# A change to a kernel

A Trainium2 kernel in raw Bass. Each change is traced through the code before it is run; then its result is given, and at the end why.

## The inputs

The reference program's inputs, by name, type and shape:

~~~text
x: float32 [12500, 64]
src: int32 [200000]
dst: int32 [200000]
edge_attr_64: float32 [200000, 64]
edge_weight1: float32 [200000, 1]
L0_gnn_We1: float32 [64, 64]
L0_gnn_be1: float32 [64]
L0_gnn_We2: float32 [64, 64]
L0_gnn_be2: float32 [64]
L0_gnn_Wn1: float32 [128, 128]
L0_gnn_bn1: float32 [128]
L0_gnn_Wn2: float32 [128, 64]
L0_gnn_bn2: float32 [64]
L0_gnn_Ws1: float32 [64, 64]
L0_gnn_bs1: float32 [64]
L0_gnn_Ws2: float32 [64, 64]
L0_gnn_bs2: float32 [64]
~~~

## The kernel

This version passes the check below. Parts that the changes do not touch are left out, as marked.

~~~python
from contextlib import ExitStack
import numpy as np
import concourse.bass as bass
from concourse import mybir
from concourse.alu_op_type import AluOpType as ALU
F32 = mybir.dt.float32
BF16 = mybir.dt.bfloat16
I32 = mybir.dt.int32
U8 = mybir.dt.uint8
ACT = mybir.ActivationFunctionType
AX_X = mybir.AxisListType.X
LN2 = float(np.log(2.0))
P = 128
PAIR = 2 * P
QUAD = 2 * PAIR
HALF = 64
W = 46
RING = 4
ARING = 16
EPS = 1e-5
SHARES = 2
# ... lines 22 to 27 left out
ROWS_TURN = (12, 8, 12, 12, 8, 12, 12, 8, 12, 12, 8, 12)
HAND = 8
ROWS_FIRST = tuple(sum(ROWS_TURN[:n]) for n in range(len(ROWS_TURN)))
# ... lines 31 to 34 left out
def steps(eng, first, last, peel, unroll, body, tail=0):
# ... lines 36 to 50 left out
def gnn_layer(nc, x, src, dst, edge_attr, dist, We1, be1, We2, be2, Wn1, bn1, Wn2, bn2,
              Ws1, bs1, Ws2, bs2, out):
    N, D = x.shape
    E = src.shape[0]
    F = 2 * D
    assert D == 64 and F == P and N > P
    PB = 125
    GN = 4 * PB
# ... lines 59 to 65 stand in the diff
    SB += SB % 2
    NQ = -(-E // QUAD)
    FULL = E // QUAD
    REM = E - FULL * QUAD
    REMP = REM - PAIR
    assert FULL == NQ - 1 and REMP > 0 and PAIR % REMP == 0 and REMP % 64 == 0
    NT = 4 * NQ
    RG = -(-NQ // P)
    RL = NQ - (RG - 1) * P
    assert RG > 1 and RL > 1
    ROW_QUADS = [ROWS0 + ROWS_EVERY * i for i in range(ROWS_N)]
# ... lines 77 to 91 stand in the diff
        return P if g < RG - 1 else RL
    with ExitStack() as ctx:
        ctx.enter_context(nc.allow_non_contiguous_dma(reason="small tables"))
        def sb(name, shape, dt=F32):
            return ctx.enter_context(nc.sbuf_tensor(name, shape, dt))
# ... lines 97 to 99 left out
        b_tab = nc.dram_tensor("b_tab", (N, F), F32, kind="Internal").ap()
# ... lines 101 to 115 left out
        ws1 = sb("ws1", [P, D])
# ... lines 117 to 120 left out
        ws2d = sb("ws2d", [P, 2, D])
# ... lines 122 to 124 left out
        bs1c = sb("bs1c", [P, 1])
# ... lines 126 to 131 left out
        rows_d = sb("rows_d", [P, RG, QUAD])
        rel_u8 = sb("rel_u8", [P, RG, QUAD], U8)
        dmin = sb("dmin", [P, RG, 2])
# ... lines 135 to 140 stand in the diff
        w_all = sb("w_all", [1, NQ * 2], I32)
        wb_all = sb("wb_all", [1, NQ * 2], I32)
        srcT = sb("srcT", [P, NT], I32)
# ... lines 144 to 148 left out
        acc = sb("acc", [P, SB * P])
        xs = sb("xs", [P, NB, D])
# ... lines 151 to 153 left out
        share = sb("share", [P, SHARES, 4, F])
# ... lines 155 to 169 left out
        dst_i = rows_d[:, :, :].rearrange("p g e -> p (g e)")[:, 0:NT].bitcast(I32)
        row_at = rows_i[0:1, :, :, :].rearrange("p a g e -> p (a g e)")[:, 0:ROWS_N * P]
        gen_flat = sb("gen_flat", [P, 10 * P])
# ... lines 173 to 181 stand in the diff
        ps_xe, ps_s = ps[:, 4, :], ps[:, 7, :]
        ps_hg = [ps[:, 6, :], ps[:, 5, :]]
        ps_t = [ps[:, 4, 0:2 * PB], ps[:, 5, 0:2 * PB]]
        ps_sh = [ps[0:PB, 0:2, 0:2 * F], ps[0:PB, 2:4, 0:2 * F]]
        ps_iota = ps_s[:, 3 * P:3 * P + W]
        ps_lt = ps[:, 0:2, 3 * P:3 * P + PB]
# ... lines 188 to 195 stand in the diff
        ld_soon = sem("ld_soon")
        ld_dst, ld_dist, ld_wn, ld_w, ld_bd, ld_b = (sem(n) for n in (
            "ld_dst", "ld_dist", "ld_wn", "ld_w", "ld_bd", "ld_b"))
# ... lines 199 to 206 left out
        sh_st = [sem(f"sh_st{k}") for k in range(SHARES)]
        xg_b, lt_mm, lt_e, ls_mm, ls_b = (sem(n) for n in ("xg_b", "lt_mm", "lt_e", "ls_mm", "ls_b"))
        s_ea = {k: sem(f"s_ea{k}") for k in range(0, RING, 2)}
        s_ga = [sem(f"s_ga{k}") for k in range(ARING)]
        s_bw = {k: sem(f"s_bw{k}") for k in range(0, BRING, 2)}
        s_rel = {k: sem(f"s_rel{k}") for k in range(0, RING, 2)}
        xe_t, xe_e, oht_b, oh_b, z_mm, z_abs, z_exp, z_ln, hid_b, hg_mm, gc_b, msg_b, sc_mm, flushed = (
# ... lines 214 to 222 left out
        x_sum, x_two, xc_ready = sem("x_sum"), sem("x_two"), sem("xc_ready")
        h_mm, h_abs, h_relu, h_exp, h_ln, h_b, y_mm, y_add, y_sq, y_sum, y_out, s_out = (sem(n) for n in (
            "h_mm", "h_abs", "h_relu", "h_exp", "h_ln", "h_b", "y_mm", "y_add", "y_sq", "y_sum", "y_out", "s_out"))
        v_eps, v_ln, r_exp, r_sq, r_cor, r_ready = (sem(n) for n in ("v_eps", "v_ln", "r_exp", "r_sq", "r_cor", "r_ready"))
        block = ctx.enter_context(nc.Block())
        def row(v):
            return v.rearrange("(a f) -> a f", a=1)
        def col(v):
            return v.rearrange("(f a) -> f a", a=1)
# ... lines 232 to 237 stand in the diff
        def _(sp):
            def load_tail(t, to, done):
                sp.dma_start(to[0:RL - 1, RG - 1, :],
# ... lines 241 to 274 left out
            def load_bw(q, v, firsts):
                if reached(q, BRING):
                    sp.wait_ge(z_mm, q - (BRING - 2))
                for n, first in enumerate(firsts):
                    sp.dma_start(bw[n % 2 * HALF:n % 2 * HALF + W, v + n // 2, :].bitcast(U8),
                                 b_bytes[bass.ds(first, W * F * 4)].rearrange("(r b) -> r b", b=F * 4)).then_inc(s_bw[v], 16)
            def load_rows(q):
# ... lines 282 to 289 left out
                first, n = ROWS_FIRST[turn], ROWS_TURN[turn]
# ... lines 291 to 296 left out
            def hand_rows(q):
                i, off = divmod(q - (ROWS0 - 4), ROWS_EVERY)
                if 0 <= i < ROWS_N and off == 0:
                    quad = ROW_QUADS[i]
                    sp.wait_ge(s_stage[i % 2], P * 16 * (i // 2 + 1))
                    sp.wait_ge(xe_t, quad - (ARING - 1))
                    sp.dma_start(ga[:, quad % ARING, 1, 1, :], stage[:, i % 2, :]).then_inc(handed, 16)
# ... lines 304 to 309 stand in the diff
            load_x(0)
            for q in range(0, RING, 2):
                load_ea(q, q)
# ... lines 313 to 317 left out
            def store_share(g, slot):
                if isinstance(g, int) and g < SHARES:
                    sp.wait_ge(sh_act, g + 1)
# ... lines 321 to 326 stand in the diff
                sp.wait_ge(sh_st[slot], half * 16 + 16)
            for g in range(SHARES):
                store_share(g, g)
# ... lines 330 to 334 left out
            def fast_step(q, v):
                if v % 2:
                    return
                u = v % RING
                n = 1 if isinstance(q, int) and q == NQ - 1 else 2
                if v % 4 == 0:
                    m = min(4, NQ - q)
                    _, starts[0:2 * m] = nc.values_load_multi_w_load_instructions(
                        wb_all[0:1, bass.ds(q * 2, 2 * m)], engines=(mybir.EngineType.SP,), min_val=0, max_val=(N - W) * F * 4,
                        skip_runtime_bounds_check_because=IN_RANGE)
                firsts = starts[v % 4 * 2:v % 4 * 2 + 2 * n]
                load_rel(q, u)
                load_bw(q, v, firsts)
                if reached(q, RING):
                    load_ea(q, u)
                load_rows(q)
                hand_rows(q)
# ... lines 352 to 360 left out
            def store(g):
                sp.wait_ge(y_out, g + 1)
                rows = out[bass.ds(g * GN, GN), :].rearrange("(p b) d -> p (b d)", b=4)
                sp.dma_start(rows, xs[0:PB, bass.ds(g * 4, 4), :].rearrange("p b d -> p (b d)")).then_inc(s_out, 16)
# ... lines 365 to 373 left out
            with sp.Else():
                sp.sem_inc(handed, (ROWS0 - ARING) // HAND * 16)
# ... lines 376 to 382 left out
                for q in range(BRING, NQ):
                    if q in X_STEP:
                        load_x(X_STEP[q])
                    stored, made, node = (q - 12) // 4, (q - 7) // 4, (q - (ahead + STEPS - 1)) // STEPS
                    if q % 4 == 0 and 1 <= stored < NG:
                        share_stored(stored // 2, stored % 2)
                    fast_step(q, q % BRING)
                    if q % 4 == 3 and SHARES <= made < NG:
# ... lines 391 to 399 stand in the diff
            pool.wait_ge(consts, 1)
            pool.affine_select(out=ident[:, :], in_=ident[:, :], compare_op=ALU.not_equal, fill=1.0,
# ... lines 402 to 410 left out
            def fast_step(q):
                if q == 0:
                    pool.wait_ge(ld_soon, 16)
                if q == SOON:
                    pool.wait_ge(row_e, 1)
                if q >= P and q % P == 0:
                    pool.wait_ge(row_e, 2 * RG + q // P + 1)
                if q >= ARING:
                    pool.wait_ge(xe_t, q - (ARING - 1))
                to, idx, done = ga[:, q % ARING], srcT[:, 4 * q:4 * q + 4], s_ga[q % ARING]
                if q in ROW_QUADS:
                    gather(to, idx, 0, done)
                    gather(to, idx, 1, done)
                    gather(to, idx, 2, done, 32)
                else:
                    gather_rows(to, idx, done)
# ... lines 427 to 445 left out
        def _(pe):
            pe.wait_ge(consts, 2)
            def transpose_rows(k, g, n):
                rows = rows_of(g)
                if n >= 2:
                    pe.wait_ge(row_e, n - 1)
                for t in range(4):
                    first = (t // 2) * PAIR + t % 2
                    mm = pe.transpose(ps[:, 6 + n % 2, t * P:t * P + rows],
                                      rows_f[k][0:rows, g, first:first + PAIR - 1:2], ident[0:rows, 0:rows])
                mm.then_inc(row_t, 1)
            def turn(g):
                pe.wait_ge(ld_x[0], 16)
                for h in range(2):
                    mm = pe.transpose(ps_t[g % 2][:, h * PB:(h + 1) * PB],
                                      xs[0:PB, 4 * g + 2 * h:4 * g + 2 * h + 2, :].rearrange("p c d -> p (c d)"),
                                      ident[0:PB, 0:PB])
                mm.then_inc(t_mm, 1)
            def shares(g):
                pe.wait_ge(t_e, g + 1)
                for h in range(2):
                    for c in range(2):
                        half = slice(c * D, (c + 1) * D)
                        mm = pe.matmul(ps_sh[g % 2][:, c, h * F:(h + 1) * F], xT[half, g % 2, h, :], wn1[half, 1, :],
                                       start=True, stop=True)
                mm.then_inc(sh_mm, 1)
# ... lines 472 to 474 left out
            pe.transpose(ps[0:1, 5, 0:P], spanmax[:, 0:1], ident[:, :]).then_inc(span_t, 1)
# ... lines 476 to 500 left out
            for hg in ps_hg:
                mm = pe.matmul(hg, ident[:, :], bsum[:, :, :, :].rearrange("p h k d -> p (h k d)"), start=True, stop=True)
# ... lines 503 to 505 left out
            def transposes(q, v):
# ... lines 507 to 509 left out
                if v % HAND == 0 and reached(q, ARING):
                    pe.wait_ge(handed, q * (16 // HAND) - (16 // HAND * ARING - 16))
# ... lines 512 to 515 left out
                for j in range(2):
                    mm = pe.transpose(ps_xe[:, PAIR + j * P:PAIR + (j + 1) * P],
                                      ga[:, v, j, :, :].rearrange("p k d -> p (k d)"), ident[:, :])
                mm.then_inc(xe_t, 1)
            def gates_in(u, slot):
                for j in range(2):
                    half = slice(j * D, (j + 1) * D)
                    for k in range(2):
                        mm = pe.matmul(ps[k * D:(k + 1) * D, 2 * (u % 2) + j, PAIR:PAIR + P], we1[half, :],
                                       xe[half, slot, 0, k * P:(k + 1) * P], start=True, stop=True)
                return mm
            def share_turn(s):
                pe.wait_ge(xg_b, s)
                for h in range(2):
                    mm = pe.transpose(ps_lt[:, h, :], xg[0:PB, 2 * h:2 * h + 2, :].rearrange("p c d -> p (c d)"),
                                      ident[0:PB, 0:PB])
                mm.then_inc(lt_mm, 4)
            def share_half(s, h):
                pe.wait_ge(lt_e, s - (2 * h + 1))
                for c in range(2):
                    half = slice(c * D, (c + 1) * D)
                    mm = pe.matmul(ps_lsh[:, c, :], xT[half, 0, h, :], wn1[half, 1, :], start=True, stop=True,
                                   skip_group_check=True)
                mm.then_inc(ls_mm, 2)
# ... lines 540 to 544 left out
            def front(q, v, node=None, share_off=None):
                u, b = v % RING, v % BRING
                pe.wait_ge(xe_e, q + 1)
                if reached(q, 2):
                    pe.wait_ge(hid_b, q - 1)
                pe.wait_ge(oht_b, q + 1)
                pe.wait_ge(s_bw[b - b % 2], per_ring(q, b, BRING, 64) - (32 if isinstance(q, int) and q == NQ - 1 else 0))
                for end in range(2):
                    for k in range(2):
                        half = slice(k * D, (k + 1) * D)
                        near = slice(k * HALF, k * HALF + W)
                        weights, rows = (wn1[half, 0, :], xe[half, u, 1, :]) if end == 0 else (bw[near, b, :], ohT[near, u % 2, :])
                        pe.matmul(ps[:, 2 * (u % 2) + k, 0:PAIR], weights, rows,
                                  start=(end == 0), stop=(end == 1), skip_group_check=True)
                if node is not None:
                    node_step(q, *node)
                if share_off is not None:
                    share_step(q, share_off)
                gates_in(u, u).then_inc(z_mm, 1)
            def mid(q, u, hg):
                pe.wait_ge(hid_b, q + 1)
                pe.wait_ge(filled, q + 1)
                for t in range(4):
                    pe.matmul(hg[:, t * D:(t + 1) * D], hid[:, u % 2, t * P:(t + 1) * P], wn2[:, :],
                              start=False, stop=False, skip_group_check=True)
                gates = hg[:, PAIR:2 * PAIR].rearrange("p (k j d) -> p k j d", k=2, j=2)
                for j in range(2):
                    mm = pe.matmul(gates[:, :, j, :], hid[:, u % 2, QUAD + j * P:QUAD + (j + 1) * P],
                                   we2[:, :].rearrange("p (k d) -> p k d", k=2),
                                   start=False, stop=(j == 1), skip_group_check=True)
                mm.then_inc(hg_mm, 1)
            def back(q, u, sums=ps_s):
                pe.wait_ge(oh_b, q + 1 if isinstance(q, int) and q == NQ - 1 else q + 2)
                pe.wait_ge(msg_b, q + 1)
                if reached(q, 1) and sums is ps_s:
                    pe.wait_ge(flushed, q)
                for j in range(2):
                    for k in range(2):
                        mm = pe.matmul(sums[k * D:(k + 1) * D, 0:W], msg[:, u % 2, 2 * k + j, :],
                                       oh[:, u, 2 * k + j, :], start=(j == 0), stop=(j == 1))
                mm.then_inc(sc_mm, 1)
            def node_hidden(g, hidden_units=ps_h):
                sums = acc[:, bass.ds(g * GN, GN)].rearrange("f (p b) -> f b p", b=4)
                for h in range(2):
                    for c in range(2):
                        mm = pe.matmul(hidden_units[:, c, :], ws1d[:, h, :, :].rearrange("f i d -> f (i d)"), sums[:, 2 * h + c, :],
                                       start=(h == 0), stop=(h == 1), skip_group_check=True)
                mm.then_inc(h_mm, 1)
            def node_out(g, y=ps_y):
                pe.wait_ge(h_b, g + 1)
                if reached(g, 1):
                    pe.wait_ge(y_add, g)
                for c in range(2):
# ... lines 598 to 603 stand in the diff
                    node_hidden(g)
                if off == 3:
                    node_out(g)
            def fast_step(s, v, node=None, share_off=None):
                known = isinstance(s, int)
                u = v % RING
                if known and s == 0:
                    transposes(0, 0)
                    transposes(1, 1)
                if not known or s < NQ:
                    front(s, v, node, share_off)
                if not known or s + 2 < NQ:
                    transposes(s + 2, (v + 2) % ARING)
                if not known or s >= 3:
                    back(s - 3, (u - 3) % RING)
                if not known or 1 <= s <= NQ:
                    mid(s - 1, (u - 1) % RING, ps_hg[(u - 1) % 2])
            def general_step(q, u):
                pe.wait_ge(s_ea[u - u % 2], per_ring(q, u, RING, 16) + (16 if isinstance(q, int) and q == NQ - 1 else 0))
# ... lines 623 to 627 left out
                for end in range(2):
                    for j in range(2):
                        mm = pe.transpose(ps[:, 4 + end, PAIR + j * P:PAIR + (j + 1) * P],
                                          ga[:, end, j, :, :].rearrange("p k d -> p (k d)"), ident[:, :])
                mm.then_inc(xe_t, 1)
# ... lines 633 to 642 left out
                with pe.Fori(0, SB // 2) as b:
                    for k in range(2):
# ... lines 645 to 647 left out
                        for t in range(4):
                            mm = pe.matmul(ps_s[0:D, 0:P], msg[:, u % 2, t, :], gen_oh[:, k, t, :],
                                           start=(t == 0), stop=(t == 3))
                        mm.then_inc(g_mm[k], 1)
            general = general_of(pe)
# ... lines 653 to 661 stand in the diff
                for s in range(SHARE0, ARING):
                    fast_step(s, s, None, s % 4)
                with pe.Fori(ARING, SHARE1 - ARING + 1, ARING) as s:
                    for u in range(ARING):
                        fast_step(s + u, u, None, u % 4)
                steps(pe, SHARE1, NODE0, 0, ARING, fast_step)
# ... lines 668 to 690 stand in the diff
            def evacuate_rows(to, g, n):
                act.wait_ge(row_t, n + 1)
                rows = rows_of(g)
                tv = to[:, 4 * P * g:4 * (P * g + rows)].rearrange("p (r t) -> p t r", t=4)
                pv = ps[:, 6 + n % 2, :].rearrange("p (t r) -> p t r", t=4)[:, :, 0:rows]
# ... lines 696 to 709 left out
            for h in range(2):
                half = slice(h * D, (h + 1) * D)
                act.dma_start(be1c[half, :], col(be1)).then_inc(ld_w, 16)
                act.dma_start(bs1c[half, :], col(bs1)).then_inc(ld_w, 16)
                act.dma_start(ws1[half, :], Ws1).then_inc(ld_w, 16)
# ... lines 715 to 722 left out
            for h in range(2):
                ins = act.activation(iota_p[h * HALF:(h + 1) * HALF, :], iota_pi[h * HALF:(h + 1) * HALF, :], ACT.Copy,
                                     bias=float(-HALF * h))
# ... lines 726 to 748 left out
            for r in range(RG):
                tv, pv = evacuate_rows(cutT, r, RG + 1 + r)
                act.activation(tv, pv, ACT.Sigmoid, bias=cutb[:, 0:1], scale=-5.0).then_inc(row_e, 1)
# ... lines 752 to 762 left out
            def sizes(q, u):
# ... lines 764 to 769 left out
                act.activation(lg[:, u % 2, QUAD:QUAD + PAIR].rearrange("p (j e) -> p j e", j=2), z[:, :, PAIR:PAIR + P],
                               ACT.Abs, bias=be1c[:, 0:1]).then_inc(z_abs, 1)
            def exps(q, u):
                act.wait_ge(z_abs, q + 1)
                act.activation(lg[:, u % 2, :], lg[:, u % 2, :], ACT.Exp, scale=-1.0).then_inc(z_exp, 1)
            def logs(q, u):
                act.wait_ge(z_exp, q + 1)
                act.activation(lg[:, u % 2, :], lg[:, u % 2, :], ACT.Ln, bias=1.0).then_inc(z_ln, 1)
            def fill(q, hg, ring):
                if reached(q, ring):
                    act.wait_ge(msg_b, q - (ring - 1))
                act.copy(hg, bsum[:, :, :, :].rearrange("p h k d -> p (h k d)")).then_inc(filled, 1)
            def share_rows(s):
                act.copy(xg[0:PB, :, :], xs[0:PB, bass.ds(s + 2 - SHARE0 + 4 * SHARES, 4), :]).then_inc(xg_b, 4)
# ... lines 784 to 786 left out
            def fast_step(q, u, node=None, share_off=None):
                if isinstance(q, int) and q == 0:
                    evacuate(0, 0)
                    evacuate(1, 1)
                sizes(q, u)
                if share_off == 0:
                    share_turned(q)
                if node is not None and node[1] == 0:
                    node_sizes(node[0])
                if not isinstance(q, int) or q + 2 < NQ:
                    evacuate(q + 2, (u + 2) % RING)
                exps(q, u)
                fill(q, ps_hg[u % 2], 2)
                logs(q, u)
                if share_off == 2:
                    share_rows(q)
                if node is not None:
                    node_step(*node)
            def general_step(q, u):
                act.wait_ge(xe_t, q + 1)
                act.copy(xe[:, 0, :, :].rearrange("p h e -> p (h e)"), ps_xe[:, :])
                act.copy(xe[:, 1, 1, :], ps[:, 5, PAIR:2 * PAIR]).then_inc(xe_e, 1)
# ... lines 809 to 812 left out
            def node_sizes(g, z=ps_h):
                act.wait_ge(h_mm, g + 1)
                act.activation(lgn[:, :].rearrange("p (c n) -> p c n", c=2), z, ACT.Abs, bias=bs1c[:, 0:1]).then_inc(h_abs, 1)
                act.activation(reln[:, :].rearrange("p (c n) -> p c n", c=2), z, ACT.Relu, bias=bs1c[:, 0:1]).then_inc(h_relu, 1)
            def node_log(g):
                act.wait_ge(h_abs, g + 1)
                act.activation(lgn[:, :], lgn[:, :], ACT.Exp, scale=-1.0).then_inc(h_exp, 1)
                act.wait_ge(h_exp, g + 1)
                act.activation(lgn[:, :], lgn[:, :], ACT.Ln, bias=1.0).then_inc(h_ln, 1)
            def node_square(g):
# ... lines 823 to 832 stand in the diff
                if off == 5:
                    node_square(g)
                if off == 6:
                    node_root(g)
# ... lines 837 to 847 stand in the diff
                        act.wait_ge(ld_x[1], 16)
                    fast_step(s, s % RING, None, s % 4 if s >= 2 else None)
                for n in range(2, NS):
                    act.wait_ge(ld_x[n], 16)
                    with act.Fori(4 * X_GROUPS[n] - 8, 4 * X_GROUPS[n + 1] - 11, 4) as s:
                        for u in range(4):
                            fast_step(s + u, u, None, u)
                for s in range(SHARE1 - 4, SHARE1):
                    fast_step(s, s % RING, None, 0 if s % 4 == 0 else None)
                steps(act, SHARE1, NODE0, 0, RING, fast_step)
# ... lines 858 to 883 stand in the diff
            def link(ins):
                chain[0] += 1
                ins.then_inc(dve_chain, 1)
                dve.wait_ge(dve_chain, chain[0])
            dve.memset(rows_i[:, 1, RG - 1, :], N - 1).then_inc(rows_filled, 1)
            dve.memset(cutb[:, :], 17.5)
            dve.memset(epsb[:, :], EPS)
# ... lines 891 to 898 left out
            link(dve.tensor_copy(quad_f[:, :], iota_pi[:, :]))
            for g in range(RG):
                past = P * g - (NODE0 - BACK)
# ... lines 902 to 908 stand in the diff
            link(ins)
            link(dve.tensor_scalar(lim_b[:, :], lim_b[:, :], float(GN * SHARES - W - (W - 1)), None, ALU.max))
            dve.wait_ge(ld_dst, 16 * N_DST)
            link(dve.tensor_copy(rows_f[1][:, :, :], rows_i[:, 1, :, :]))
            drows = rows_f[1][:, :, :].rearrange("p g (k e) -> p g k e", k=2)
            dve.tensor_reduce(dmax[:, :, 0, :], drows, AX_X, ALU.max)
            link(dve.tensor_reduce(dmin[:, :, :], drows, AX_X, ALU.min))
            link(dve.tensor_scalar(dmin[:, :, :], dmin[:, :, :], float(N - W), None, ALU.min))
            dve.tensor_copy(w_i[:, :, :], dmin[:, :, :]).then_inc(w_ready, 1)
            dve.tensor_scalar(wb_i[:, :, :], dmin[:, :, :], float(F * 4), None, ALU.mult).then_inc(wb_ready, 1)
# ... lines 919 to 934 left out
            dve.tensor_scalar(flag_i[0:1, 0:1], flagf[0:1, 0:1], W - 0.5, None, ALU.is_gt).then_inc(flag_ready, 1)
# ... lines 936 to 980 left out
            def one_hot(q, u):
                if reached(q, 2):
                    dve.wait_ge(sc_mm, q - 1)
                dve.tensor_tensor(oh[:, u, :, :], ps_iota.unsqueeze(1).broadcast_to([P, 4, W]),
                                  relT[:, quad_cols(q)].unsqueeze(2).broadcast_to([P, 4, W]), ALU.is_equal).then_inc(oh_b, 1)
# ... lines 986 to 1014 left out
            def flush(q, at, sums=ps_s):
# ... lines 1016 to 1019 left out
                for k in range(2):
                    half = slice(k * D, (k + 1) * D)
                    ins = dve.tensor_tensor(acc[half, bass.ds(firsts[k], W)], acc[half, bass.ds(firsts[k], W)],
                                            sums[half, 0:W], ALU.add)
                ins.then_inc(flushed, 1)
            def share_half(s, g, half, slot, h):
                dve.wait_ge(ls_mm, s - SHARE0)
                if h == 0:
                    dve.wait_ge(sh_st[slot], half * 16)
                dve.tensor_copy(share[0:PB, slot, 2 * h:2 * h + 2, :], ps_lsh).then_inc(ls_b, 2)
            def fast_step(s, u, node=None, shares=None, at=None):
                known = isinstance(s, int)
                if known and s == 0:
                    pick(0, 0)
                    pick(1, 1)
                if shares is not None:
                    dve.wait_ge(z_ln, s)
                    share_half(s, *shares)
                if node is not None and node[1] == 4:
                    dve.wait_ge(z_ln, s)
                    node_add(node[0])
                if not known or 1 <= s <= NQ:
                    hidden(s - 1, (u - 1) % RING)
                if not known or 2 <= s <= NQ + 1:
                    message(s - 2, (u - 2) % RING, ps_hg[(u - 2) % 2])
                if node is not None:
                    node_step(*node)
                if not known or s + 2 < NQ:
                    pick(s + 2, (u + 2) % RING)
                if not known or 1 <= s <= NQ:
                    one_hot(s - 1, (u - 1) % RING)
                if not known or s >= 3:
                    if at is None or at == 0:
                        load_places(s - 3, 1 if at is None else RING)
                    flush(s - 3, at or 0)
            ACC3 = -(-SB * P // 3)
            def center(k):
                dve.tensor_reduce(xmean[0:PB, bass.ds(k * 4, 4)], xs[0:PB, bass.ds(k * 4, 4), :], AX_X,
                                  ALU.add).then_inc(x_sum, 1)
                dve.wait_ge(x_sum, k + 1)
                dve.scalar_tensor_tensor(out=xs[0:PB, bass.ds(k * 4, 4), :], in0=xs[0:PB, bass.ds(k * 4, 4), :],
                                         scalar=2.0, in1=bs2r[0:PB, :].unsqueeze(1).broadcast_to([PB, 4, D]),
                                         op0=ALU.mult, op1=ALU.add).then_inc(x_two, 1)
                dve.wait_ge(x_two, k + 1)
                dve.scalar_tensor_tensor(
                    out=xs[0:PB, bass.ds(k * 4, 4), :],
                    in0=xmean[0:PB, bass.ds(k * 4, 4)].unsqueeze(2).broadcast_to([PB, 4, D]),
                    scalar=-2.0 / D, in1=xs[0:PB, bass.ds(k * 4, 4), :], op0=ALU.mult, op1=ALU.add).then_inc(xc_ready, 1)
            def general_step(q, u):
# ... lines 1069 to 1072 left out
                with dve.Fori(0, SB // 2) as b:
                    for k in range(2):
# ... lines 1075 to 1084 left out
                        dve.tensor_tensor(acc[0:D, cols], acc[0:D, cols], ps_s[0:D, 0:P],
                                          ALU.add).then_inc(g_add[k], 1)
                dve.memset(flagf[0:1, 1:2], 0.0).then_inc(flushed, 1)
            def node_hidden(g):
                dve.wait_ge(h_relu, g + 1)
                dve.wait_ge(h_ln, g + 1)
                dve.tensor_tensor(hidn[:, :], reln[:, :], lgn[:, :], ALU.add).then_inc(h_b, 1)
            def node_add(g, y=ps_y):
                dve.wait_ge(y_mm, g + 1)
                dve.wait_ge(xc_ready, g + 1)
                rows = xs[0:PB, bass.ds(g * 4, 4), :].rearrange("p (h c) d -> p c h d", c=2)
                dve.tensor_tensor(rows, y.rearrange("p c (h d) -> p c h d", h=2), rows, ALU.add).then_inc(y_add, 1)
            def node_sum(g):
                dve.wait_ge(y_sq, g + 1)
                dve.tensor_reduce(svar[0:PB, :], sq[0:PB, :, :], AX_X, ALU.add).then_inc(y_sum, 1)
                dve.wait_ge(y_sum, g + 1)
                dve.tensor_scalar(veps[0:PB, :], svar[0:PB, :], 1.0 / D, EPS, ALU.mult, ALU.add).then_inc(v_eps, 1)
            def node_scale(g):
                y, a, c = rstd[0:PB, :], rsq[0:PB, :], rcor[0:PB, :]
                dve.wait_ge(r_exp, g + 1)
                dve.scalar_tensor_tensor(out=a, in0=y, scalar=-0.5, in1=y, op0=ALU.mult, op1=ALU.mult).then_inc(r_sq, 1)
                dve.wait_ge(r_sq, g + 1)
                dve.wait_ge(v_eps, g + 1)
                dve.tensor_tensor(c, a, veps[0:PB, :], ALU.mult).then_inc(r_cor, 1)
                dve.wait_ge(r_cor, g + 1)
                dve.scalar_tensor_tensor(out=a, in0=c, scalar=1.5, in1=y, op0=ALU.add, op1=ALU.mult).then_inc(r_ready, 1)
# ... lines 1111 to 1116 stand in the diff
                if off == 6:
                    node_sum(g)
                if off == 7:
                    node_scale(g)
            dve.wait_ge(w_loaded, 32)
            general = general_of(dve)
            with dve.If(general):
                dve.memset(acc[:, :], 0.0).then_inc(acc_zeroed, 1)
# ... lines 1125 to 1127 left out
                for k in range(2):
                    dve.tensor_tensor(dstT.rearrange("p (q k j) -> p q k j", k=2, j=2)[:, :, k],
                                      relT[:, :].rearrange("p (q k j) -> p q k j", k=2, j=2)[:, :, k],
                                      w_bc.rearrange("p (q c) -> p q c", c=2)[:, :, k:k + 1].broadcast_to([P, NQ, 2]),
                                      ALU.add).then_inc(g_dst, 1)
                dve.wait_ge(g_dst, 2)
                dve.tensor_copy(dst_i, dstT).then_inc(g_dst, 1)
                dve.memset(flagf[0:1, 1:2], 0.0).then_inc(g_add[1], 1)
                steps(dve, 0, NQ, RING, RING, general_step, tail=1)
                for n in range(NS):
# ... lines 1138 to 1148 stand in the diff
                        dve.wait_ge(acc_zeroed, 3)
                    fast_step(s, s)
                    if s < 3:
                        dve.memset(acc[:, s * ACC3:min((s + 1) * ACC3, SB * P)], 0.0).then_inc(acc_zeroed, 1)
                def four_steps(k, half, slot, last, this):
# ... lines 1154 to 1163 left out
                dve.tensor_scalar(row_at, row_at, float(D * 4), None, ALU.mult).then_inc(row_ready, 1)
# ... lines 1165 to 1169 left out
                steps(dve, (NG + 1) * RING, NODE0, 0, RING,
                      lambda s, u: fast_step(s, u, at=None if isinstance(s, int) else u))
                with dve.Fori(0, EARLY) as g:
                    for u in range(STEPS):
                        fast_step(g * STEPS + (NODE0 + u), (NODE0 + u) % RING, (g, u), None, u % RING)
                for s in range(TAIL0, NQ):
                    fast_step(s, s % RING, group_at(s))
                load_places(NQ - 3, 3)
                message(NQ - 2, (NQ - 2) % RING, ps_hg[(NQ - 2) % 2])
# ... lines 1179 to 1195 stand in the diff
    import numpy as _np
    import concourse.bacc as _bacc
    from concourse import mybir as _mybir
# ... lines 1199 to 1210 left out
~~~

## The check

Each version is built for the chip and then run in the instruction-level simulator with its race detector on. The run must end, and the outputs must be finite and agree with the reference within bounds. A version can fail by a data race, a semaphore race, a deadlock, NaN or inf, wrong values, a read of memory that it has not written, or a refusal by the build. The simulator fills memory that was never written with NaN and refuses most reads of bytes that still belong to an earlier tile. The race detector takes semaphore waits and drains, with what follows from them, as order. Queue order serves between TensorE's matmuls and transposes, except in the row-tile case below; on another engine it does not order a compute instruction's write after an earlier compute instruction's read, whatever the distance. It also counts as data races, when nothing orders them, two engines on one PSUM bank and 32-partition quadrant, reads included; two matmuls from different row tiles of one tiling mode into one bank and quadrant; and two Pool instructions in which different Q7 cores both read or both write the same 16 partitions, the cores being counted from each operand's start partition. A wait on an engine's compute instruction covers its earlier compute instructions. Most reads of SBUF or PSUM bytes last written under another tensor's name are refused, padding included.

## Change 1, to the kernel above

~~~diff
--- before.py
+++ after.py
@@ -59,7 +59,7 @@
     NG = N // GN
     NB = 4 * NG
     assert NG * GN == N
-    X_GROUPS = [0, 2, 6, 10, 14, 18, 22, NG]
+    X_GROUPS = [0, 2, 6, 10, 14, 18, 22, NG - 1, NG]
     NS = len(X_GROUPS) - 1
     X_STEP = {4 * X_GROUPS[n] - 16: n for n in range(2, NS)}
     SB = -(-N // P)
@@ -77,15 +77,19 @@
     assert sum(ROWS_TURN) == P and all(n % 4 == 0 for n in ROWS_TURN) and 2 * len(ROWS_TURN) == ROWS_EVERY
     assert ROWS0 % HAND == 0 and ROWS_EVERY % HAND == 0 and ROWS0 >= ROWS_EVERY and ROW_QUADS[-1] < NQ - 4
     STEPS = 8
-    NODE0 = 206
+    NODE0 = 198
     BACK = 4
     EARLY = NG - 3
     TAIL0 = NODE0 + STEPS * EARLY
-    assert NODE0 % 2 == 0 and EARLY % 2 == 0 and TAIL0 + STEPS < NQ < TAIL0 + STEPS + 3
+    assert NODE0 % 2 == 0 and EARLY % 2 == 0 and TAIL0 + 2 * STEPS == NQ - 1
     SHARE0 = 4
     SHARE1 = SHARE0 + 4 * (NG - SHARES)
     LATE = 16
     assert SHARES == 2 and SHARE0 % 4 == 0 and SHARE1 % ARING == 0 and SHARE1 < NODE0
+    LAST = NG - 1
+    TAIL1 = TAIL0 + STEPS
+    PIECES = ((0, 3), (3, 1))
+    DONE = NQ - 3
     def group_at(s):
         return EARLY + (s - TAIL0) // STEPS, (s - TAIL0) % STEPS
     def rows_of(g):
@@ -135,6 +139,7 @@
         dmax = sb("dmax", [P, RG, 3, 2])
         lim = sb("lim", [P, RG])
         lim_b = sb("lim_b", [P, RG])
+        late = sb("late", [P, 1])
         quad_f = sb("quad_f", [P, 1])
         w_i = sb("w_i", [P, RG, 2], I32)
         wb_i = sb("wb_i", [P, RG, 2], I32)
@@ -173,9 +178,12 @@
         gen_oh = gen_flat[:, 0:8 * P].rearrange("p (k t w) -> p k t w", k=2, w=P)
         gen_idx = gen_flat[:, 8 * P:8 * P + 8].bitcast(I32)
         gen_rel = gen_flat[:, 9 * P:9 * P + 8].rearrange("p (k t) -> p k t", k=2)
-        lgn = sb("lgn", [P, 2 * PB])
-        reln = sb("reln", [P, 2 * PB])
-        hidn = sb("hidn", [P, 2 * PB])
+        lgn3 = sb("lgn3", [P, 3 * PB])
+        lgn = lgn3[:, 0:2 * PB]
+        reln3 = sb("reln3", [P, 3 * PB])
+        reln = reln3[:, 0:2 * PB]
+        hidn3 = sb("hidn3", [P, 3 * PB])
+        hidn = hidn3[:, 0:2 * PB]
         sq = sb("sq", [P, 4, D])
         svar, veps, lvar, rstd, rsq, rcor = (sb(n, [P, 4]) for n in ("svar", "veps", "lvar", "rstd", "rsq", "rcor"))
         ps = ctx.enter_context(nc.psum_tensor("ps", [P, 8, 512], F32))
@@ -188,8 +196,8 @@
         ps_lsh = ps[0:PB, 2:4, 3 * P:4 * P]
         ps_h = ps[:, 0:2, 3 * P:3 * P + PB]
         ps_y = ps[0:PB, 2:4, 3 * P:4 * P]
-        ps_h_end = ps[:, 2:4, 3 * P:3 * P + PB]
-        ps_y_end = ps[0:PB, 0:2, 3 * P:4 * P]
+        ps_h_last = ps[0:D, 3, 0:3 * PB]
+        ps_y_last = [ps[0:PB, 2, 0:3 * D], ps[0:PB, 1, 0:D]]
         ps_s_end = ps[:, 4, :]
         ld_src = [sem(f"ld_src{k}") for k in range(2)]
         ld_x = [sem(f"ld_x{k}") for k in range(NS)]
@@ -232,6 +240,11 @@
         def general_of(eng):
             eng.wait_ge(flag_ready, 1)
             return eng.value_load(flag_i[0:1, 0:1], min_val=0, max_val=1)
+        LAST0 = PB // 15 * 15
+        def store_last(eng, p0, p1):
+            eng.wait_ge(y_out, NG)
+            eng.dma_start(out[LAST * GN:NG * GN, :].rearrange("(b p) d -> p b d", p=PB)[p0:p1],
+                          xs[p0:p1, LAST * 4:NG * 4, :]).then_inc(s_out, 16)
         N_DST = 4
         XCOLS = 3 * RG
         @block.sync
@@ -304,6 +317,10 @@
                 if q > ROWS0 and q % HAND == 0 and q not in ROW_QUADS:
                     sp.sem_inc(handed, 16)
             def load_x(n):
+                if X_GROUPS[n] == LAST:
+                    sp.dma_start(xs[0:PB, LAST * 4:NG * 4, :],
+                                 x[LAST * GN:NG * GN, :].rearrange("(b p) d -> p b d", p=PB)).then_inc(ld_x[n], 16)
+                    return
                 some = slice(X_GROUPS[n], X_GROUPS[n + 1])
                 sp.dma_start(xs[0:PB, :, :].rearrange("p (g b) d -> p g (b d)", b=4)[:, some, :],
                              x.rearrange("(g p b) d -> p g (b d)", p=PB, b=4)[:, some, :]).then_inc(ld_x[n], 16)
@@ -321,6 +338,10 @@
                     sp.wait_ge(sh_dve, g + 1)
                 else:
                     sp.wait_ge(ls_b, (g - SHARES) * 4 + 4)
+                if isinstance(g, int) and g == LAST:
+                    sp.dma_start(b_tab[g * GN:NG * GN, :].rearrange("(b p) f -> p b f", p=PB),
+                                 share[0:PB, slot, :, :]).then_inc(sh_st[slot], 16)
+                    return
                 sp.dma_start(b_tab[bass.ds(g * GN, GN), :].rearrange("(p b) f -> p (b f)", b=4),
                              share[0:PB, slot, :, :].rearrange("p b f -> p (b f)")).then_inc(sh_st[slot], 16)
             def share_stored(half, slot):
@@ -391,9 +412,10 @@
                         store_share(made, made % 2)
                     if q % STEPS == (ahead - 1) % STEPS and 0 <= node < EARLY:
                         store(node)
-            for g in range(EARLY, NG):
+            for g in range(EARLY, LAST):
                 store(g)
-            sp.wait_ge(s_out, 16 * NG)
+            store_last(sp, 0, LAST0)
+            sp.wait_ge(s_out, 16 * (NG + 1))
         @block.gpsimd
         def _(pool):
             pool.memset(ident[:, :], 0.0).then_inc(consts, 1)
@@ -598,6 +620,17 @@
                     mm = pe.matmul(y[:, c, :], hidn[:, c * PB:(c + 1) * PB],
                                    ws2d[:, :, :].rearrange("f h d -> f (h d)"), start=True, stop=True)
                 mm.then_inc(y_mm, 1)
+            def node_hidden_last(i):
+                b0, n = PIECES[i]
+                first = LAST * GN + b0 * PB
+                pe.matmul(ps_h_last[:, 0:n * PB], ws1[:, :], acc[:, first:first + n * PB], start=True, stop=True,
+                          skip_group_check=True).then_inc(h_mm, 1)
+            def node_out_last(i):
+                pe.wait_ge(h_b, LAST + i + 1)
+                for b in range(PIECES[i][1]):
+                    mm = pe.matmul(ps_y_last[i][:, b * D:(b + 1) * D], hidn3[0:D, b * PB:(b + 1) * PB], ws2d[0:D, 0, :],
+                                   start=True, stop=True, skip_group_check=True)
+                mm.then_inc(y_mm, 1)
             def node_step(s, g, off):
                 if off == 0:
                     pe.wait_ge(flushed, s - BACK)
@@ -653,9 +686,12 @@
             with pe.If(general):
                 steps(pe, 0, NQ, RING, RING, general_step, tail=1)
                 pe.wait_ge(flushed, NQ)
-                with pe.Fori(0, NG) as g:
+                with pe.Fori(0, LAST) as g:
                     node_hidden(g)
                     node_out(g)
+                for i in range(2):
+                    node_hidden_last(i)
+                    node_out_last(i)
             with pe.Else():
                 for s in range(SHARE0):
                     fast_step(s, s)
@@ -668,23 +704,29 @@
                 with pe.Fori(0, EARLY - 1, 2) as g:
                     for u in range(2 * STEPS):
                         fast_step(g * STEPS + (NODE0 + u), (NODE0 + u) % ARING, (g + u // STEPS, u % STEPS))
-                for s in range(TAIL0, NQ):
-                    front(s, s % ARING, group_at(s) if s < NQ - 1 else None)
-                    if TAIL0 < s < NQ - 1:
+                for s in range(TAIL0, TAIL1):
+                    fast_step(s, s % ARING, group_at(s))
+                for s in range(TAIL1, NQ - 1):
+                    front(s, s % ARING, group_at(s))
+                    if TAIL1 < s:
                         transposes(s + 1, (s + 1) % ARING)
                     back(s - 3, (s - 3) % RING)
+                    if s == NQ - 2:
+                        front(NQ - 1, (NQ - 1) % ARING)
                     mid(s - 1, (s - 1) % RING, ps_hg[(s - 1) % 2])
+                back(NQ - 4, (NQ - 4) % RING)
+                mid(NQ - 2, (NQ - 2) % RING, ps_hg[(NQ - 2) % 2])
                 back(NQ - 3, (NQ - 3) % RING)
-                pe.wait_ge(flushed, NQ - 1 - BACK)
-                node_hidden(NG - 2, ps_h_end)
+                pe.wait_ge(flushed, DONE)
+                node_hidden_last(0)
                 mid(NQ - 1, (NQ - 1) % RING, ps_hg[(NQ - 1) % 2])
                 back(NQ - 2, (NQ - 2) % RING)
-                node_out(NG - 2, ps_y_end)
                 back(NQ - 1, (NQ - 1) % RING, ps_s_end)
                 pe.wait_ge(flushed, NQ)
-                pe.wait_ge(h_relu, NG - 1)
-                node_hidden(NG - 1, ps_h_end)
-                node_out(NG - 1, ps_y_end)
+                pe.wait_ge(h_relu, NG)
+                node_hidden_last(1)
+                node_out_last(0)
+                node_out_last(1)
         @block.scalar
         def _(act):
             act.preload_act_table_set("sigmoid_and_others")
@@ -823,10 +865,26 @@
                 act.wait_ge(y_add, g + 1)
                 act.activation(sq[0:PB, :, :], xs[0:PB, bass.ds(g * 4, 4), :], ACT.Square).then_inc(y_sq, 1)
             def node_root(g):
-                act.wait_ge(y_sum, g + 1)
+                act.wait_ge(y_sum, g + 1 if not isinstance(g, int) or g < LAST else g + 2)
                 act.activation(lvar[0:PB, :], svar[0:PB, :], ACT.Ln, bias=epsb[0:PB, 0:1], scale=1.0 / D).then_inc(v_ln, 1)
                 act.wait_ge(v_ln, g + 1)
                 act.activation(rstd[0:PB, :], lvar[0:PB, :], ACT.Exp, scale=-0.5).then_inc(r_exp, 1)
+            def node_sizes_last(i):
+                n = PIECES[i][1] * PB
+                act.wait_ge(h_mm, LAST + i + 1)
+                act.activation(lgn3[0:D, 0:n], ps_h_last[:, 0:n], ACT.Abs, bias=bs1c[0:D, 0:1]).then_inc(h_abs, 1)
+                act.activation(reln3[0:D, 0:n], ps_h_last[:, 0:n], ACT.Relu, bias=bs1c[0:D, 0:1]).then_inc(h_relu, 1)
+            def node_log_last(i):
+                n = PIECES[i][1] * PB
+                act.wait_ge(h_abs, LAST + i + 1)
+                act.activation(lgn3[0:D, 0:n], lgn3[0:D, 0:n], ACT.Exp, scale=-1.0).then_inc(h_exp, 1)
+                act.wait_ge(h_exp, LAST + i + 1)
+                act.activation(lgn3[0:D, 0:n], lgn3[0:D, 0:n], ACT.Ln, bias=1.0).then_inc(h_ln, 1)
+            def node_square_last(i):
+                b0, n = PIECES[i]
+                act.wait_ge(y_add, LAST + i + 1)
+                act.activation(sq[0:PB, b0:b0 + n, :], xs[0:PB, LAST * 4 + b0:LAST * 4 + b0 + n, :],
+                               ACT.Square).then_inc(y_sq, 1)
             def node_step(g, off):
                 if off == 0:
                     node_log(g)
@@ -837,11 +895,16 @@
             general = general_of(act)
             with act.If(general):
                 steps(act, 0, NQ, RING, RING, general_step, tail=1)
-                with act.Fori(0, NG) as g:
+                with act.Fori(0, LAST) as g:
                     node_sizes(g)
                     node_log(g)
                     node_square(g)
                     node_root(g)
+                for i in range(2):
+                    node_sizes_last(i)
+                    node_log_last(i)
+                    node_square_last(i)
+                node_root(LAST)
             with act.Else():
                 for s in range(ARING):
                     if s == SHARE0 - 2:
@@ -858,26 +921,31 @@
                 with act.Fori(0, EARLY) as g:
                     for u in range(STEPS):
                         fast_step(g * STEPS + (NODE0 + u), (NODE0 + u) % RING, (g, u))
-                for q in range(TAIL0, NQ):
+                for q in range(TAIL0, TAIL1):
+                    fast_step(q, q % RING, group_at(q))
+                for q in range(TAIL1, NQ):
                     node = group_at(q) if q < NQ - 1 else None
                     sizes(q, q % RING)
                     if node is not None and node[1] == 0:
                         node_sizes(node[0])
-                    if TAIL0 < q < NQ - 1:
+                    if TAIL1 < q < NQ - 1:
                         evacuate(q + 1, (q + 1) % RING)
                     exps(q, q % RING)
-                    fill(q, ps_hg[q % 2], 2)
+                    if q < NQ - 1:
+                        fill(q, ps_hg[q % 2], 2)
                     logs(q, q % RING)
+                    if q == NQ - 1:
+                        fill(q, ps_hg[q % 2], 2)
                     if node is not None:
                         node_step(*node)
-                node_sizes(NG - 2, ps_h_end)
-                node_log(NG - 2)
-                node_square(NG - 2)
-                node_sizes(NG - 1, ps_h_end)
-                node_log(NG - 1)
-                node_root(NG - 2)
-                node_square(NG - 1)
-                node_root(NG - 1)
+                node_sizes_last(0)
+                node_log_last(0)
+                node_sizes_last(1)
+                node_log_last(1)
+                node_square_last(0)
+                node_square_last(1)
+                node_root(LAST)
+            store_last(act, LAST0, PB)
         @block.vector
         def _(dve):
             chain = [0]
@@ -902,7 +970,10 @@
                 ins = dve.tensor_scalar(lim[:, g:g + 1], quad_f[:, :], GN / STEPS,
                                         GN / STEPS * past + GN + W - 1.0, ALU.mult, ALU.add)
             link(ins)
-            link(dve.tensor_scalar(lim[:, :], lim[:, :], GN * (NG - 1) + W - 1.0, None, ALU.min))
+            link(dve.tensor_scalar(lim[:, :], lim[:, :], GN * LAST + W - 1.0, None, ALU.min))
+            link(dve.tensor_scalar(late[:, :], quad_f[:, :], DONE - P * (RG - 1) - 0.5, float(PIECES[0][1] * PB),
+                                   ALU.is_gt, ALU.mult))
+            link(dve.tensor_tensor(lim[:, RG - 1:RG], lim[:, RG - 1:RG], late[:, :], ALU.add))
             for g in range(RG):
                 last = GN * (SHARES + 1) + GN / 4 * (P * g - (SHARE0 + LATE + 3)) - W
                 ins = dve.tensor_scalar(lim_b[:, g:g + 1], quad_f[:, :], GN / 4, last - (W - 1.0), ALU.mult, ALU.add)
@@ -1111,6 +1182,24 @@
                 dve.wait_ge(r_ready, g + 1)
                 rows = xs[0:PB, bass.ds(g * 4, 4), :]
                 dve.tensor_tensor(rows, rows, a.unsqueeze(2).broadcast_to([PB, 4, D]), ALU.mult).then_inc(y_out, 1)
+            def node_hidden_last(i):
+                n = PIECES[i][1] * PB
+                dve.wait_ge(h_relu, LAST + i + 1)
+                dve.wait_ge(h_ln, LAST + i + 1)
+                dve.tensor_tensor(hidn3[0:D, 0:n], reln3[0:D, 0:n], lgn3[0:D, 0:n], ALU.add).then_inc(h_b, 1)
+            def node_add_last(i):
+                b0, n = PIECES[i]
+                dve.wait_ge(y_mm, LAST + i + 1)
+                dve.wait_ge(xc_ready, NG)
+                rows = xs[0:PB, LAST * 4 + b0:LAST * 4 + b0 + n, :]
+                dve.tensor_tensor(rows, ps_y_last[i].rearrange("p (b d) -> p b d", d=D), rows, ALU.add).then_inc(y_add, 1)
+            def node_sum_last(i):
+                b0, n = PIECES[i]
+                dve.wait_ge(y_sq, LAST + i + 1)
+                dve.tensor_reduce(svar[0:PB, b0:b0 + n], sq[0:PB, b0:b0 + n, :], AX_X, ALU.add).then_inc(y_sum, 1)
+                if i == 1:
+                    dve.wait_ge(y_sum, NG + 1)
+                    dve.tensor_scalar(veps[0:PB, :], svar[0:PB, :], 1.0 / D, EPS, ALU.mult, ALU.add).then_inc(v_eps, 1)
             def node_step(g, off):
                 if off == 2:
                     node_hidden(g)
@@ -1138,11 +1227,16 @@
                     dve.wait_ge(ld_x[n], 16)
                 for k in range(NG):
                     center(k)
-                with dve.Fori(0, NG) as g:
+                with dve.Fori(0, LAST) as g:
                     node_hidden(g)
                     node_add(g)
                     node_sum(g)
                     node_scale(g)
+                for i in range(2):
+                    node_hidden_last(i)
+                    node_add_last(i)
+                    node_sum_last(i)
+                node_scale(LAST)
             with dve.Else():
                 for s in range(RING):
                     if s == 3:
@@ -1179,17 +1273,16 @@
                 hidden(NQ - 1, (NQ - 1) % RING)
                 one_hot(NQ - 1, (NQ - 1) % RING)
                 flush(NQ - 3, 0)
-                node_hidden(NG - 2)
                 message(NQ - 1, (NQ - 1) % RING, ps_hg[(NQ - 1) % 2])
                 flush(NQ - 2, 1)
+                node_hidden_last(0)
                 flush(NQ - 1, 2, ps_s_end)
-                node_add(NG - 2, ps_y_end)
-                node_sum(NG - 2)
-                node_hidden(NG - 1)
-                node_scale(NG - 2)
-                node_add(NG - 1, ps_y_end)
-                node_sum(NG - 1)
-                node_scale(NG - 1)
+                node_add_last(0)
+                node_hidden_last(1)
+                node_sum_last(0)
+                node_add_last(1)
+                node_sum_last(1)
+                node_scale(LAST)
 _INS = ["x", "src", "dst", "edge_attr_64", "edge_weight1"] + [
     "L0_gnn_" + n for n in ("We1", "be1", "We2", "be2", "Wn1", "bn1", "Wn2", "bn2", "Ws1", "bs1", "Ws2", "bs2")]
 def kernel(**inputs):
~~~

### Trace

1. Hunks in order.
- `X_GROUPS` gains `NG - 1`, which adds one `ld_x` semaphore and one `X_STEP` entry.
- `NODE0` goes from 206 to 198, the assert changes, and `LAST`, `TAIL1`, `PIECES`, `DONE` are new.
- `late` is a new [P,1] tile.
- `lgn/reln/hidn` become views of 375-column tiles.
- `ps_h_last` is bank 3, partitions 0:64, columns 0:375. `ps_y_last` is bank 2, columns 0:192, and bank 1, columns 0:64.
- `store_last` splits partitions at `LAST0` = 120 and uses `y_out` and `s_out`.
- `load_x` and `store_share` use a `(b p)` layout for the last group.
- SP's final stores change, and its wait becomes `16*(NG+1)`.
- PE gains `node_hidden_last` and `node_out_last`, with new general and fast tails.
- ACT gains the `*_last` helpers, a new `node_root` wait, a new tail and `store_last`.
- DVE gains `late` in `lim`, the `*_last` helpers and a new tail.

2. Numbers. The new assert gives NQ = TAIL0+17, TAIL0 being 8 lower than before. The old assert then reads oldTAIL0+8 < oldTAIL0+9 < oldTAIL0+11, which agrees. Write T = TAIL0. Then TAIL1 = T+8, group NG-3 runs at T..T+7, group NG-2 at T+8..T+15, NQ-1 = T+16 and DONE = T+14. EARLY is even, so T ≡ 198 ≡ 6 mod 16 and NQ-1 is even. `SHARE1 % 16 == 0`, `SHARE1 < 198` and EARLY even allow NG = 25 (SHARE1 = 96). Then T = 374 and NQ = 391, so RG = 4 and RL = 7.

3. Are transposes and evacuations still counted once? On PE, `fast_step` for s = T..T+7 issues transposes T+2..T+9. The second loop issues s+1 for s = T+9..T+15, which is T+10..T+16. ACT evacuates q+2 up to T+9, then T+10..T+16. Every quad is covered once.

4. Can the hoisted `front(NQ-1)` at s = NQ-2 be met? It waits for `xe_e` ≥ NQ, `hid_b` ≥ NQ-2, `oht_b` ≥ NQ and its `s_bw` loads.
- ACT's evacuate(NQ-1) follows sizes(NQ-2), which needs front(NQ-2); transposes(NQ-1) is already issued.
- hidden(NQ-3) and pick(NQ-1) come in DVE steps NQ-2 and NQ-3.
- Ahead of hidden(NQ-3), DVE needs message(NQ-5), whose mid was issued at PE step NQ-4, flush(NQ-6), and node offset 6 of group NG-2 (`y_sq`, ACT step NQ-4).

None of these lies behind the hoisted front, so no cycle forms there.

5. ACT's tail order is sizes(NQ-1), exps, logs, then fill(NQ-1), which waits for `msg_b` ≥ NQ-2, i.e. message(NQ-3) in DVE step NQ-1. That needs mid(NQ-3), issued right after the hoisted front. ACT's `node_root(NG-2)` at q = NQ-3 needs `y_sum` from DVE step NQ-3, and DVE's `node_scale(NG-2)` at step NQ-2 needs that `r_exp`; both are met. PE issues backs up to NQ-5 in the loop, then NQ-4..NQ-1, and mids up to NQ-3, then NQ-2 and NQ-1. The counts are whole.

6. Does `node_hidden_last(0)` collide in bank 3? NQ-2 is odd, so front(NQ-2) writes banks 2 and 3, read by sizes(NQ-2) on ACT and hidden(NQ-2) on DVE. `mid(NQ-2)` precedes it on PE with `pe.wait_ge(hid_b, NQ-1)`. DVE's hidden lines are left out; hidden(NQ-2) consumes `lg`, which ACT's `z_ln` places after sizes(NQ-2). `node_add(NG-2)` read banks 2:4 in DVE step T+12, earlier than that wait covers. Bank 3 is free at that point.

7. Does the read of `acc` race with flushes? The matmul reads columns LAST·500..+375 after `flushed` ≥ NQ-3, while flush(NQ-3..NQ-1) may still write. `late` is 375 where p > DONE-384-0.5 = 3.5, i.e. for quads 388..390 = NQ-3..NQ-1. For those the unclamped limit is 62.5·(388-194)+545 = 12670, clamped to 12045 and raised to 12420 = 12375+45. The old limit has the same shape, first column + W-1. The comparison lines are left out; as printed, these quads either start at 12375 or beyond, or set the general flag. Partitions ≥ 7 of the last row group hold the fill N-1 = 12499, which exceeds 12420.

8. Does the earlier `NODE0` need more of the data? `past` uses `NODE0 - BACK`, so `lim` follows it. A miss selects the general path, which step 11 checks.

9. Second piece on PE. `node_hidden_last(1)` overwrites bank 3 after `h_relu` ≥ NG, which is the Relu of piece 0 (count LAST+1) and covers the Abs before it. On ACT, `node_sizes_last(1)` writes `lgn3` and `reln3` at columns 0:125. DVE's `node_hidden_last(0)` reads both tiles at 0:375. Is that write ordered after that read? ACT waits only for `h_mm` ≥ LAST+2. Before incrementing it PE waits for `flushed` ≥ NQ. On DVE, `node_hidden_last(0)` stands before `flush(NQ - 1, 2, ps_s_end)`, so that wait covers it. The order closes through `flushed`. ACT's own in-place Ln of piece 0 is covered by the same chain through `h_ln`.

10. `hidn3` reuse. PE's `node_out_last(0)` reads `hidn3[0:D, 0:375]`, and DVE's `node_hidden_last(1)` writes 0:125. `node_add_last(0)` stands before it and waits for `y_mm` ≥ LAST+1, which closes it.
- Bank 2 is written by `node_out_last(0)` and was last read for quad NQ-2 (step 6).
- Bank 1 was read for quad NQ-1, and `mid(NQ-1)` waits for `hid_b` ≥ NQ.
- `node_out_last(1)` writes bank 1, a different bank from bank 2, which DVE reads in `node_add_last(0)`.
- `node_hidden_last(0)` on DVE overwrites `hidn` after `node_add(NG-2)` saw `y_mm`.
- ACT's writes of `lgn3` for piece 0 follow `h_mm`, behind `flushed` ≥ NQ-3, later than DVE's `node_hidden(NG-2)`.

No cycle appears: flush(NQ-1) needs back(NQ-1), and `h_ln` for piece 0 needs only fill(NQ-1) and `h_mm`.

11. General path. `node_hidden_last(0)` writes bank 3 after `node_out(LAST-1)` wrote `ps_y` in banks 2:4. DVE's `node_add(LAST-1)` reads banks 2:4 upon `y_mm`. PE has no `y_add` wait before `node_hidden_last(0)`: `node_out(g)` waited only for `y_add` ≥ g. The old `node_hidden` wrote banks 0:2, so it had no such clash. This is a PE write and a DVE read in bank 3, quadrants 0 and 1, with no order between them. The Trainium skill, "PSUM — Partial Sum Buffer", counts disjoint columns of one bank and quadrant as a collision. It arises only if the flag selects the general branch.

12. Counters in the tail. `y_sum` reaches NG+1 after two pieces, and `node_root(LAST)` waits for g+2 = NG+1. `v_ln`, `r_exp`, `v_eps` and `y_out` reach NG. `node_sum_last(0)` writes `svar` after `y_sq`, which ACT raises after `node_root(NG-2)` has read it. `s_out` receives LAST stores plus two halves, 16·(NG+1), and SP waits for the full count.

13. Values and layout. Node LAST·500+b·125+p sits at `xs[p, LAST*4+b]` in load, share, `b_tab` store and output alike, matching `acc` columns b·125+p. `ws1` holds Ws1 on both halves, so K = 128 sums the two `acc` halves. The lines filling `ws2d` are left out; the block diagonal implied by `node_out` makes `ws2d[0:D, 0, :]` the weight. `X_STEP` gains 4·24-16 = 80, and ACT's last `Fori` runs from 88 to 89, one trip covering 88..91, before the loop at 92. `share_rows(90)` reads `xs` slots 96..99 after `ld_x[7]`.

14. Weighing. The fast path shows no open race, cycle or miscount. The only fault found is the bank 3 clash of step 11, met only if the tighter limits push the data onto the general path, which the printed lines do not decide. The riskiest fast-path access is ACT's overwrite of `lgn3/reln3` for piece 1, closed by `pe.wait_ge(flushed, NQ)`. The forecast is a pass, with a data race the likeliest alternative.

Verdict before the run: it passes the check (chance of passing: 66 in 100).

### Result

The version failed with a data race.

~~~text
PsumBankConflict: PSUM bank conflict (core 0): DVE READ(ps) and the earlier PE WRITE(ps) both use PSUM bank 3, partitions 0-31, and nothing orders them: the earlier instruction is PE instruction #161303 and engine DVE is only synchronized with PE instructions through #161302.
Prior Instruction I-15369 :  PE Matmult out=[dt.float32@ps_set+1536:[[4096, 64], [1, 375]]] in=[dt.float32@acc_set+12000:[[12544, 128], [1, 375]], dt.float32@ws1_set:[[64, 128], [1, 64]]] start_tensor_calc=True stop_tensor_calc=True tile_size=(128, 64) tile_position=(0, 0)  update:S[h_mm]++1
Current Instruction I-21253 : DVE TensorTensor out=[dt.float32@xs_set:R[DVE_tmp_21260][[6400, 125], [64, 2], [128, 2], [1, 64]]] in=[dt.float32@ps_set+1408:[[4096, 125], [512, 2], [1, 128]], dt.float32@xs_set:R[DVE_tmp_21260][[6400, 125], [64, 2], [128, 2], [1, 64]]] op=AluOpType.add  update:S[y_add]++1
~~~

## Trying a fix

Step 11 found it: PE #161303 is `node_hidden_last(0)` of the general branch (bank 3, offset 1536, `acc` column 12000), DVE's read at 1408 is `node_add(LAST-1)`, and PE is known only through #161302. PE needs `y_add` at `LAST` first.

~~~diff
--- before.py
+++ after.py
@@ -690,4 +690,5 @@
                     node_hidden(g)
                     node_out(g)
+                pe.wait_ge(y_add, LAST)
                 for i in range(2):
                     node_hidden_last(i)
~~~

DVE raises `y_add` to `LAST` in its own loop, needing nothing from the later PE pieces, so the wait can be met and orders the read of banks 2 and 3 before both pieces. Piece 1 follows `h_b`, which covers ACT's reads of bank 3; bank 1 was read before `h_b`. No count changes. The remaining risk is a second fault in left-out lines or in the fast tail. Chance of passing: 85 in 100.

The patched version passed the check.

The run bears out the cause: with PE's wait for `y_add` at `LAST` the check passes, though the patched version was not run on a chip. The wait cures the fault by ordering the write after the read. It gives up the overlap of piece 0's hidden matmul with `node_add(LAST-1)`. A general-branch copy of `ps_h_last` in bank 0 would be another place to mend, with its reads moved too; that was not run.

## Why change 1 failed

The rule is that two engines may not meet unordered in one PSUM bank and quadrant, even at disjoint columns. The Trainium skill, "PSUM — Partial Sum Buffer", adds that such an overlap raises a collision error and can give the reader wrong data, so a run on a chip could end in that error, with wrong data, whenever the two overlap in time. Before the change `node_hidden` kept to banks 0:2 in the general branch (only the fast tail passed it `ps_h_end`, in banks 2:4), and `node_out` guarded its writes to banks 2:4 through `y_add`.

The trace in hindsight. Step 11 found the exact pair. Step 14 then discounted it as "met only if the tighter limits push the data onto the general path, which the printed lines do not decide", and forecast a pass. It left the branch undecided and still weighed the general one as unlikely, with no printed line to support that. It also named the tighter limits as the only route, although `flag_i` comes from comparing `flagf` with `W - 0.5` and no printed line fixes its value.

The printed code gave reason not to rule the branch out. Step 8 noted that `lim` moves with `NODE0`, cut from 206 to 198, and that a miss selects the general path. An unordered pair that stands whenever a reachable branch runs should have outweighed a fast path resting on an unknown flag.

The numbers in steps 2, 7 and 13 hold. The trace named no second fault, and the patched version showed none in the check.

To carry over. When a change points an instruction at another PSUM bank, check in every run-time branch, the fallback included, that waits order it, directly or through other engines, against every other engine's reads and writes of that bank and quadrant, even at disjoint columns. An unordered pair in a data-selected branch counts as a fault unless a printed line shows that the branch cannot run.
